# A change to a kernel

A Trainium2 kernel in raw Bass. Each change is traced through the code before it is run; then its result is given, and at the end why.

## The inputs

The reference program's inputs, by name, type and shape:

~~~text
L0_attn_hidden_states: float32 [4, 1024, 256]
L0_attn_Wq: float32 [256, 256]
L0_attn_bq: float32 [256]
L0_attn_Wk: float32 [256, 256]
L0_attn_bk: float32 [256]
L0_attn_Wv: float32 [256, 256]
L0_attn_bv: float32 [256]
L0_attn_Wo: float32 [256, 256]
L0_attn_bo: float32 [256]
L0_attn_emb_rel_k: float32 [1, 9, 16]
L0_attn_emb_rel_v: float32 [1, 9, 16]
L0_ffn_gate_w: float32 [256, 8]
L0_ffn_gate_b: float32 [8]
L0_ffn_w1: float32 [8, 256, 1024]
L0_ffn_w3: float32 [8, 256, 1024]
L0_ffn_w2: float32 [8, 1024, 256]
~~~

## The kernel

This version passes the check below. Parts that the changes do not touch are left out, as marked.

~~~python
import concourse.bass as bass
from concourse import mybir
from contextlib import ExitStack
F32 = mybir.dt.float32
BF16 = mybir.dt.bfloat16
F16 = mybir.dt.float16
ALU = mybir.AluOpType
ACT = mybir.ActivationFunctionType
AX = mybir.AxisListType
P = 128
NB, L, E = 4, 1024, 256
H, D = 16, 16
T = NB * L
NT = T // P
TB = L // P
KC = E // P
CH = 512
NC = T // CH
CT = CH // P
W = 4
NM = 2 * W + 1
HG = 4
# ... lines 23 to 25 left out
MROWS = 2
BW = P + 2 * W
X = 8
# ... lines 29 to 34 stand in the diff
EPS = 1e-5
Q_PLACES = ((0, 3, 1), (3, 6, 2), (4, 5, 1))
K_PLACES = ((2, 5, 1), (1, 6, 4), (0, 1, 1))
def after(eng, sem, value):
    if not (isinstance(value, int) and value <= 0):
        eng.wait_ge(sem, value)
def scratch(nc):
    def dram(name, shape, dt):
        return nc.dram_tensor(name, shape, dt, kind="Internal").ap()
    return dict(
        xn=dram("xn_rows", [T, E], F32),
        q=dram("q_rows", [T, E], F32),
        k=dram("k_rows", [W + T + W, E], F32),
        v=dram("v_rows", [W + T + W, E], F32),
# ... lines 49 to 58 stand in the diff
        def ps(name, shape, dt=F32):
            return ctx.enter_context(nc.psum_tensor("a_" + name, shape, dt))
        def sem(name):
            return ctx.enter_context(nc.semaphore("a_" + name))
# ... lines 63 to 76 left out
        xn = sb("xn", [P, CT, E])
        xnT = sb("xnT", [P, 2, KC, CH])
        qkT = sb("qkT", [P, 2 * KC, CH])
        rest = sb("rest", [P, 2 * KC, CH])
        logits = sb("logits", [P, NT, X])
# ... lines 82 to 86 left out
        pT = ps("pT", [P, 2, CH])
        pqk = ps("pqk", [P, 2 * KC, CH])
        pv = ps("pv", [P, 2, CH])
        w_in, const_ok, x_in = sem("w_in"), sem("const_ok"), sem("x_in")
        dchain, var_ok, std_ok, xn_ok = sem("dchain"), sem("var_ok"), sem("std_ok"), sem("xn_ok")
        tp_ok, xnT_ok, qk_ok, v_ok, qkT_ok = sem("tp_ok"), sem("xnT_ok"), sem("qk_ok"), sem("v_ok"), sem("qkT_ok")
        rows_ok, rel_ok, qrow_ok, krow_ok = sem("rows_ok"), sem("rel_ok"), sem("qrow_ok"), sem("krow_ok")
        v_out, rel_out, rest_ok, bias_ok = sem("v_out"), sem("rel_out"), sem("rest_ok"), sem("bias_ok")
        part_ok = [sem(f"part_ok{i}") for i in range(3)]
        st_xn, st_rows, st_v, st_pad = sem("st_xn"), sem("st_rows"), sem("st_v"), sem("st_pad")
        st_part = [sem(f"st_part{i}") for i in range(3)]
# ... lines 98 to 111 left out
        with nc.Block() as block:
            @block.sync
            def _(sp):
                sp.dma_start(xt[:], x_v[0]).then_inc(x_in, 16)
# ... lines 116 to 120 left out
                sp.dma_start(bvb[:], bv.rearrange("(o e) -> o e", o=1).broadcast_to([P, E])).then_inc(w_in, 16)
# ... lines 122 to 124 left out
                sp.dma_start(gw[:], gate_w.rearrange("(k p) e -> p k e", p=P)).then_inc(w_in, 16)
                sp.dma_start(gb[:], gate_b.rearrange("(o e) -> o e", o=1).broadcast_to([P, X])).then_inc(w_in, 16)
# ... lines 127 to 130 left out
                def put_xn(n):
                    sp.wait_ge(xn_ok, n + 1)
                    sp.dma_start(rows_view(dr["xn"])[n], xn[:]).then_inc(st_xn, 16)
                    if not isinstance(n, int) or n + 1 < NC:
                        sp.dma_start(xt[:], x_v[n + 1]).then_inc(x_in, 16)
                def put_part(n, b, u, p):
                    sp.wait_ge(part_ok[p], n + 1)
                    for a, (stack, (j0, j1, step)) in enumerate(((dr["sq"], Q_PLACES[p]), (dr["sk"], K_PLACES[p]))):
                        count = len(range(j0, j1, step))
                        for k in range(KC):
# ... lines 141 to 143 left out
                            sp.dma_start(rows[:, j0:j1:step, :], src.broadcast_to([P, count, CH])).then_inc(st_part[p], 16)
# ... lines 145 to 167 left out
            def _(pool):
                nc.gpsimd.memset(zpad[:], 0.0).then_inc(const_ok, 1)
                nc.gpsimd.memset(vx[:], 0.0).then_inc(const_ok, 1)
                pool.wait_ge(const_ok, 2)
                nc.gpsimd.memset(vx[:, :, :, D:D + 1], 1.0).then_inc(const_ok, 1)
                nc.gpsimd.memset(hmask[:], 1.0).then_inc(const_ok, 1)
                pool.wait_ge(const_ok, 4)
                nc.gpsimd.affine_select(out=hmask[:], in_=hmask[:], compare_op=ALU.is_ge, fill=0.0, base=0,
                                        pattern=[[-D, 8]], channel_multiplier=1).then_inc(const_ok, 1)
                pool.wait_ge(const_ok, 5)
                nc.gpsimd.affine_select(out=hmask[:], in_=hmask[:], compare_op=ALU.is_ge, fill=0.0, base=D - 1,
                                        pattern=[[D, 8]], channel_multiplier=-1).then_inc(const_ok, 1)
                pool.wait_ge(const_ok, 6)
                pool.wait_ge(w_in, 16 * N_LOAD)
                nc.gpsimd.tensor_tensor(rk[:], relk[:].rearrange("p (m o) -> p m o", o=1).broadcast_to([P, NM, 8]),
                                        hmask[:].rearrange("p (o h) -> p o h", o=1).broadcast_to([P, NM, 8]),
                                        ALU.mult).then_inc(const_ok, 1)
            @block.vector
            def _(dve):
# ... lines 187 to 251 left out
            def _(act):
# ... lines 253 to 260 left out
                def chunk(n, u, b):
# ... lines 262 to 266 left out
                    for a in range(2 * KC):
                        last = nc.scalar.activation(qkT[:, a, :], pqk[:, a, :], ACT.Identity,
                                                    bias=bcol[:, a // KC, a % KC:a % KC + 1],
                                                    scale=float(D) ** -0.5 if a < KC else 1.0)
# ... lines 271 to 273 left out
                    nc.scalar.copy(part[0][:], qkT[:]).then_inc(part_ok[0], 1)
# ... lines 275 to 289 left out
                    nc.scalar.copy(part[1][:], rest[:]).then_inc(part_ok[1], 1)
# ... lines 291 to 297 left out
            def _(pe):
# ... lines 299 to 341 left out
                    last.then_inc(rel_ok, 1)
                columns(0)
# ... lines 344 to 351 stand in the diff
    MLEAD = 9
    QUOTA = 52
    B1, B2, BP = 3, 3, 3
    with ExitStack() as ctx:
        def sb(name, shape, dt=F32):
            return ctx.enter_context(nc.sbuf_tensor("t_" + name, shape, dt))
        def ps(name, shape, dt=F32):
            return ctx.enter_context(nc.psum_tensor("t_" + name, shape, dt))
        def sem(name):
            return ctx.enter_context(nc.semaphore("t_" + name))
        def sems(name):
            return [sem(f"{name}{i}") for i in range(2)]
# ... lines 364 to 370 left out
        ma = sb("ma", [P, HG, TB])
        mb = sb("mb", [P, HG, TB])
# ... lines 373 to 385 stand in the diff
        s2 = ps("s2", [P, B2, CH])
        po = ps("po", [P, CH])
        misc = ps("misc", [P, CH])
        in1, in2, vin, ones_ok = sems("in1_"), sems("in2_"), sems("vin"), sem("ones_ok")
        zeros_ok, wsum_ok, wsum_in = sem("zeros_ok"), sem("wsum_ok"), sems("wsum_in")
        s1_ok, mx_ok, chain, mparts_ok, mt_ps_ok, mt_ok, m_in = (
            sem("s1_ok"), sem("mx_ok"), sem("chain"), sem("mparts_ok"), sem("mt_ps_ok"), sem("mt_ok"), sem("m_in"))
        s2_ok, exp_ok, pv_ok, ot_ok, otT_ok, oa_ok = (
            sem("s2_ok"), sem("exp_ok"), sem("pv_ok"), sem("ot_ok"), sem("otT_ok"), sem("oa_ok"))
# ... lines 395 to 404 left out
        def load_window(eng, t, u, came):
            eng.dma_start(qw[:, u, :], q_v[t]).then_inc(came[u], 16)
            eng.dma_start(kw[:, u, :], bass.AP(k_v[t].tensor, k_v[t].offset, [[E, P], [1, NM * E]])).then_inc(came[u], 16)
        q_v = dr["q"].rearrange("(n p) e -> n p e", p=P)
        k_v = dr["k"][0:T, :].rearrange("(n p) e -> n p e", p=P)
        with nc.Block() as block:
            @block.sync
            def _(sp):
                def load1(g, u):
                    for dst, src in ((q1, sq), (k1, sk)):
                        sp.dma_start(dst[0:ROWS, u], src[g]).then_inc(in1[u], 16)
                def load2(g, b, gg, u):
                    for dst, src in ((q2, sq), (k2, sk)):
                        sp.dma_start(dst[0:ROWS, u], src[g]).then_inc(in2[u], 16)
                    sp.dma_start(vx[:, u], vd[b, gg]).then_inc(vin[u], 16)
                def maximum(g, u):
                    sp.wait_ge(mt_ok, g + 1)
# ... lines 422 to 439 stand in the diff
                    if more1:
                        sp.wait_ge(s1_ok, XS * (g + 2))
# ... lines 442 to 450 left out
                with sp.Fori(0, NB - 2) as r:
                    for v in range(4):
                        step(4 * r + 2 + v, r + 1, v, v % 2)
                step(10, 3, 0, 0)
                step(11, 3, 1, 1)
# ... lines 456 to 467 stand in the diff
                        pool.wait_ge(win_early[u], 32 * (k + 1))
                    else:
                        pool.wait_ge(win_in[u], 32 * (k + 1 - (TB + 2) // 2))
                    after(pool, sum_ok, PIECES * (t - 1))
                    nc.gpsimd.tensor_tensor(prod[:, u], kw[:, u, :].rearrange("p (m e) -> p m e", m=NM),
                                            qw[:, u:u + 1, :].broadcast_to([P, NM, E]), ALU.mult).then_inc(mul_ok, 1)
                    if more:
                        pool.wait_ge(mul_ok, t + 1)
# ... lines 476 to 482 stand in the diff
                        pool.wait_ge(zero_out, 16 * N_ZERO)
                    if t % CT == 0:
# ... lines 485 to 490 stand in the diff
                            in_=xn[:, m % 2, t % CT, :], in_offset=None).then_inc(sent[m % 2], 16)
                load_rows(0)
# ... lines 493 to 501 left out
            def _(pe):
                def pass1(g, u, n):
                    h, i, half, bank = n // (2 * TB), n // 2 % TB, n % 2, turn(u, n, XS)
# ... lines 505 to 512 left out
                def pass2(g, u, n):
                    half, i, h, bank = n // (TB * HG), n // HG % TB, n % HG, turn(u, n, XS)
# ... lines 515 to 523 left out
                def values(g, u, k):
                    half, i = k // TB, k % TB
# ... lines 526 to 533 left out
                def output_rows(g, half, made):
                    pe.wait_ge(ot_ok, 2 * g + half + 1)
# ... lines 536 to 581 left out
            def _(dve):
# ... lines 583 to 585 left out
                first = [2, 3, 4, 6, 7]
# ... lines 587 to 602 left out
                def maxima(b, v):
# ... lines 604 to 623 left out
                    nc.vector.tensor_tensor(neg_v[:, b, v], mparts[:, 0], mparts[:, 1], ALU.add).then_inc(mparts_ok, 1)
# ... lines 625 to 643 left out
            def _(act):
                def copy_sums(g, half):
                    act.wait_ge(pv_ok, 2 * TB * g + TB * (half + 1))
                    after(act, otT_ok, 2 * g + half)
                    nc.scalar.copy(ot[:], po[:]).then_inc(ot_ok, 1)
                oa_v = oa[:].rearrange("p (b s i) (g h) v -> p b s g i h v", i=CT, s=2, h=HG)
                def keep_rows(b, v, half):
                    act.wait_ge(otT_ok, 2 * (NG // NB * b + v) + half + 1)
                    nc.scalar.copy(oa_v[:, b, half, v],
                                   misc[:].rearrange("p (i h v) -> p i h v", h=HG, v=VW)[:, :, :, 0:D + 1]).then_inc(oa_ok, 1)
                def keep_maximum(g):
                    act.wait_ge(mt_ps_ok, g + 1)
                    after(act, m_in, 16 * MROWS * g)
                    nc.scalar.copy(mt[:], misc[0:2 * HG * TB, 0:P // 2].bitcast(BF16)).then_inc(mt_ok, 1)
# ... lines 658 to 660 left out
                def sum_weights(i):
                    act.wait_ge(wsum_in[i % 2], 16 * (i // 2 + 1))
                    w = kw[:, i % 2, 0:KC * F]
                    nc.scalar.activation(w, w, ACT.Abs, accum_out=wsum[:, i:i + 1]).then_inc(wsum_ok, 1)
# ... lines 665 to 697 left out
                with act.Fori(1, NB - 1) as b:
                    exps(b, 0, (b - 1, final))
                    for v in range(1, final + 1):
                        exps(b, v, (b, v - 1))
                for v in range(final + 1):
# ... lines 703 to 709 stand in the diff
    def sem(name):
        return ctx.enter_context(nc.semaphore("r_" + name))
    KMAX = T // TS
    iota_k = sb("iota_k", [P, KMAX])
    iota_s = sb("iota_s", [P, NS])
    iota_i = sb("iota_i", [P, NS], I32)
# ... lines 716 to 720 left out
    first = sb("first", [P, 2, NT])
    hot = sb("hot", [P, 2, NT, X])
    rest = sb("rest", [P, NT, X])
    gap = sb("gap", [P, NT])
    eg = sb("eg", [P, NT])
    sg = sb("sg", [P, NT])
# ... lines 727 to 729 left out
    over = sb("over", [P, X, KMAX])
    slots = sb("slots", [P, X])
# ... lines 732 to 734 left out
    pick = sb("pick", [P, 2, NT, X])
    where = sb("where", [P, 2, NT])
    past = sb("past", [P, NS, X])
# ... lines 738 to 744 stand in the diff
        return a.rearrange("p (o e) -> p o e", o=1).broadcast_to([P, NT, X])
    @block.gpsimd
    def _(pool):
        count = [0]
        def then(ins):
            count[0] += 1
            ins.then_inc(made, 1)
            pool.wait_ge(made, count[0])
        then(nc.gpsimd.iota(iota_i[:], [[1, NS]], base=0, channel_multiplier=0))
        then(nc.gpsimd.memset(tri[:], 1.0))
        then(nc.gpsimd.memset(ones[:], 1.0))
        then(nc.gpsimd.affine_select(out=tri[:], in_=tri[:], compare_op=ALU.is_gt, fill=0.0, base=0,
# ... lines 757 to 762 stand in the diff
        def then(ins):
            count[0] += 1
            ins.then_inc(chain, 1)
            dve.wait_ge(chain, count[0])
        dve.wait_ge(made, CONST)
        dve.wait_ge(logits_ok, NC)
        then(nc.vector.tensor_scalar(iota_k[:], iota_i[:, 0:KMAX], float(TS), None, ALU.mult))
        for k, src in ((0, logits), (1, rest)):
            then(nc.vector.tensor_reduce(m[:, k, :], src[:], AX.X, ALU.max))
            then(nc.vector.tensor_tensor(eq[:], src[:], over_x(m[:, k, :]), ALU.is_equal))
            then(nc.vector.scalar_tensor_tensor(out=cand[:], in0=eq[:], scalar=-float(X), in1=over_n(iota_e[:]),
                                                op0=ALU.mult, op1=ALU.add))
            then(nc.vector.tensor_reduce(first[:, k, :], cand[:], AX.X, ALU.min))
            then(nc.vector.tensor_scalar_add(first[:, k, :], first[:, k, :], float(X)))
            then(nc.vector.tensor_tensor(hot[:, k], over_n(iota_e[:]), over_x(first[:, k, :]), ALU.is_equal))
            if k == 0:
                then(nc.vector.scalar_tensor_tensor(out=rest[:], in0=hot[:, 0], scalar=FAR, in1=logits[:],
                                                    op0=ALU.mult, op1=ALU.add))
        nc.vector.tensor_tensor(chosen[:], hot[:, 0], hot[:, 1], ALU.add).then_inc(chosen_ok, 1)
# ... lines 782 to 789 stand in the diff
        a, step = 0, 1
        while step < NT:
            then(nc.vector.tensor_copy(scan[:, 1 - a, 0:step, :], scan[:, a, 0:step, :]))
            then(nc.vector.tensor_tensor(scan[:, 1 - a, step:, :], scan[:, a, step:, :], scan[:, a, 0:NT - step, :], ALU.add))
            a, step = 1 - a, 2 * step
        then(nc.vector.tensor_tensor(over[:], scan[:, a, NT - 1, :].rearrange("p (e o) -> p e o", o=1).broadcast_to([P, X, KMAX]),
                                     iota_k[:].rearrange("p (o k) -> p o k", o=1).broadcast_to([P, X, KMAX]), ALU.is_gt))
        then(nc.vector.tensor_reduce(slots[:], over[:], AX.X, ALU.add))
# ... lines 798 to 816 left out
        nc.vector.tensor_copy(dst[:], where[:].rearrange("p k n -> p n k")).then_inc(dst_ok, 1)
    @block.scalar
    def _(act):
        act.wait_ge(gap_ok, 1)
        nc.scalar.activation(eg[:], gap[:], ACT.Exp).then_inc(eg_ok, 1)
    @block.tensor
    def _(pe):
        pe.wait_ge(made, CONST)
        pe.wait_ge(chosen_ok, 1)
        nc.tensor.matmul(pc, tri[:], chosen[:].rearrange("p n e -> p (n e)"), start=True, stop=True)
        nc.tensor.matmul(pt, ones[:], chosen[:].rearrange("p n e -> p (n e)"), start=True, stop=True).then_inc(count_ok, 1)
def finish_and_experts(nc, c, dr, x, Wo, bo, rel_v, band, oa, w1, w3, w2, table, iota_e, slot_expert, wsum):
    with ExitStack() as ctx:
        def sb(name, shape, dt=F32):
            return ctx.enter_context(nc.sbuf_tensor("e_" + name, shape, dt))
        def ps(name, shape, dt=F32):
            return ctx.enter_context(nc.psum_tensor("e_" + name, shape, dt))
        def sem(name):
            return ctx.enter_context(nc.semaphore("e_" + name))
        def sems(name):
            return [sem(f"{name}{i}") for i in range(2)]
        ST = TS // P
# ... lines 839 to 851 left out
        slot_is = sb("slot_is", [P, NS, X])
        picked = sb("picked", [P, NS, X])
# ... lines 854 to 860 stand in the diff
        hT = sb("hT", [P, FC, TS])
        y = sb("y", [P, 2, ST, E])
        px = ps("px", [P, KC, TS])
# ... lines 864 to 875 stand in the diff
        TSLOTS = NT
        wo = sb("wo", [P, KC, E])
# ... lines 878 to 895 left out
        on = sb("on", [P, 2, E])
# ... lines 897 to 899 left out
        c_in, set_ok, v_in = sem("c_in"), sem("set_ok"), sems("v_in")
        band_ok, e_ok, prod_ok, et_ps_ok, et_ok, rv_ok = (
            sem("band_ok"), sem("e_ok"), sem("prod_ok"), sem("et_ps_ok"), sem("et_ok"), sem("rv_ok"))
        chain, on_ok, on_ps_ok, ont_ok, att_ok, res_ok = (
            sem("chain"), sem("on_ok"), sem("on_ps_ok"), sem("ont_ok"), sem("att_ok"), sem("res_ok"))
        x_v = x.rearrange("(n p) e -> n p e", p=P)
        res = oa[:].rearrange("p n h v -> p n (h v)")[:, :, 0:E]
# ... lines 907 to 909 left out
        def slots(eng, body):
            for s in (0, 1, 2):
                body(s, s % 2, s // 2)
            with eng.Fori(1, TSLOTS // 2 - 2) as r:
                body(2 * r + 1, 1, r)
                body(2 * r + 2, 0, r + 1)
            for s in range(TSLOTS - 3, TSLOTS + 1):
                body(s, s % 2, s // 2)
            with eng.Fori(TSLOTS // 2, (NS - 3) // 2) as r:
                body(2 * r + 1, 1, r, tiles=False)
                body(2 * r + 2, 0, r + 1, tiles=False)
            for s in (NS - 2, NS - 1):
                body(s, s % 2, s // 2, tiles=False)
# ... lines 923 to 928 left out
        with nc.Block() as block:
            @block.sync
            def _(sp):
                def expert(s):
                    return sp.value_load(table[0:1, bass.ds(s, 1)], min_val=0, max_val=X - 1)
                def load(s, u):
                    sp.dma_start(xr[:, u], xs[s]).then_inc(x_in[u], 16)
                    sp.dma_start(w2s[:, u], w2[expert(s)].rearrange("(k p) f -> p k f", p=P)).then_inc(w_in[u], 16)
                def load_split(s, m):
                    after(sp, wl_ok, 2 * NPC * s - (NPC if m == 0 else 0))
                    sp.dma_start(ws[:, m], (w1, w3)[m][expert(s)].rearrange("(k p) f -> p k f", p=P)).then_inc(ws_in[m], 16)
                def slot(s, u, k, tiles=True):
                    if not isinstance(s, int) or 0 < s < NS - 1:
                        sp.wait_ge(y_ps, s)
                        load(s + 1, 1 - u)
                    if not isinstance(s, int) or s < NS - 2:
                        load_split(s + 2, 0)
                        load_split(s + 2, 1)
# ... lines 947 to 950 left out
                sp.dma_start(bob[:], bo.rearrange("(o e) -> o e", o=1).broadcast_to([P, E])).then_inc(c_in, 16)
                for m in range(NM):
                    r = m % M0 * H
                    sp.dma_start(rv[r:r + H, m // M0, :], rel_v[0, m:m + 1, :].broadcast_to([H, D])).then_inc(c_in, 16)
                load_split(1, 0)
                load_split(1, 1)
                load(1, 1)
                slots(sp, slot)
# ... lines 959 to 966 stand in the diff
                def products(t, u, k):
                    pool.wait_ge(v_in[u], 32 * (k + 1))
                    after(pool, res_ok, t - 1)
                    nc.gpsimd.tensor_tensor(xb[:, u, :], xt[:, u, :], bob[:], ALU.add)
                    after(pool, on_ok, t - 1)
                    nc.gpsimd.tensor_tensor(
                        prod[:, u].rearrange("p m (h d) -> p (m h) d", d=D),
                        vs[:, u].rearrange("p m (h d) -> p (m h) d", d=D),
                        e[:, u, :].rearrange("p (q o) -> p q o", o=1).broadcast_to([P, NM * H, D]),
                        ALU.mult).then_inc(prod_ok, 1)
                    if not isinstance(t, int) or t + 2 < NT:
                        pool.wait_ge(prod_ok, t + 1)
                        load_tile(t + 2, u)
                def slot(s, u, k, tiles=True):
                    tiles = tiles and not (isinstance(s, int) and s >= TSLOTS)
                    if tiles:
# ... lines 983 to 989 stand in the diff
                nc.gpsimd.memset(pick[:], 0.0).then_inc(set_ok, 1)
                pool.wait_ge(set_ok, 1)
# ... lines 992 to 1001 stand in the diff
                    pe.wait_ge(x_in[u], 16 * (k + 1))
                    after(pe, xl_ok, s)
                    for j in range(KC):
                        for i in range(ST):
                            last = nc.tensor.transpose(px[:, j, i * P:(i + 1) * P], xr[:, u, i, j * P:(j + 1) * P], c["ident"][:])
# ... lines 1007 to 1052 left out
                def slot(s, u, k, tiles=True):
                    first, final = isinstance(s, int) and s == 0, isinstance(s, int) and s == NS - 1
                    if first:
                        columns(0, 0, 0)
                    pe.wait_ge(xl_ok, s + 1)
                    pe.wait_ge(wl_ok, 2 * NPC * (s + 1))
                    for f in range(FC):
                        hidden(s, u, f)
                        if f == LAG:
                            pe.wait_ge(w_in[u], 16 * (k + 1))
                        if f >= LAG:
                            outputs(s, u, f - LAG)
                        elif not first:
                            outputs(s - 1, 1 - u, FC - LAG + f)
                        if f == FC - 3 and not final:
                            columns(s + 1, 1 - u, k + u)
                        stages(s, u, f, tiles, {0: [(row_columns, 1)], 2: [(project, 1), (exp_columns, 0)],
                                                5: [(relative, 0)]})
                    if final:
                        for f in range(FC - LAG, FC):
                            outputs(s, u, f)
                nc.tensor.transpose(px[0:2 * X, 0, 0:P], wsum[:], c["ident"][:]).then_inc(wt_ok, 1)
# ... lines 1075 to 1080 left out
            def _(act):
                def keep_columns(s, u):
                    act.wait_ge(xt_ps, s + 1)
                    nc.scalar.activation(xh[:, u], px[:], ACT.Copy, scale=XUP).then_inc(xt_ok, 1)
                def split_high(s, u, m, piece):
                    if piece == 0:
                        act.wait_ge(ws_in[m], 16 * (s + 1))
                    w = F // 2
                    k, cols = piece // 2, slice(piece % 2 * w, (piece % 2 + 1) * w)
                    nc.scalar.activation(wh[:, u, m, k, cols], ws[:, m, k, cols], ACT.Copy,
# ... lines 1091 to 1098 stand in the diff
                def keep_exp_columns(t, j):
                    act.wait_ge(et_ps_ok, t + 1)
                    nc.scalar.copy(eT0[:, j, :], pcol[:, 0, 0:P])
                    nc.scalar.copy(eT1[:, j, :], pcol[0:R1, 0, P:2 * P]).then_inc(et_ok, 1)
                def keep_row_columns(t, j):
                    act.wait_ge(on_ps_ok, t + 1)
                    nc.scalar.copy(onT[:, j], pcol[:, 1, :].rearrange("p (k t) -> p k t", k=KC)).then_inc(ont_ok, 1)
                def slot(s, u, k, tiles=True):
                    first, final = isinstance(s, int) and s == 0, isinstance(s, int) and s == NS - 1
                    if first:
                        nc.scalar.activation(band[:].rearrange("p n m h -> p (n m h)"),
                                             band[:].rearrange("p n m h -> p (n m h)"), ACT.Exp).then_inc(band_ok, 1)
                        act.wait_ge(band_ok, 1)
                        act.wait_ge(setup, SETUP)
                        keep_columns(0, 0)
                        for n in range(2 * NPC):
                            split_high(0, 0, n // NPC, n % NPC)
                    for f in range(FC):
                        act.wait_ge(a_ok, s * FC + f + 1)
                        after(act, h_ok, s * FC + f - 1)
                        nc.scalar.activation(sg[:, f % 2, :], pa[:, f % PA, 0, :], ACT.Silu,
                                             scale=down[:, 0, bass.ds(s, 1)]).then_inc(g_ok, 1)
                        if not final:
                            for n in SPLITS[f]:
                                split_high(s + 1, 1 - u, n // NPC, n % NPC)
                        if f == 0 and tiles and not (isinstance(s, int) and s >= TSLOTS):
                            take_exps(s, u)
                        if f == LAG - 1 and not first:
                            keep_outputs(s - 1, 1 - u, k if u else k - 1)
                        if f == FC - 2 and not final:
                            keep_columns(s + 1, 1 - u)
                        stages(s, u, f, tiles, {1: [(keep_row_columns, 1)], 3: [(keep_exp_columns, 0)]})
                    if final:
                        keep_outputs(s, u, k)
                slots(act, slot)
            @block.vector
            def _(dve):
# ... lines 1136 to 1151 left out
                def rows(t, j):
# ... lines 1153 to 1161 left out
                    nc.vector.tensor_tensor(on[:, j, :].rearrange("p (h d) -> p h d", d=D),
                                            o3[:].rearrange("p (h d) -> p h d", d=D),
                                            rz[:].rearrange("p (h o) -> p h o", o=1).broadcast_to([P, H, D]),
                                            ALU.mult).then_inc(on_ok, 1)
                def result(t, j):
                    dve.wait_ge(att_ok, t + 1)
                    nc.vector.tensor_tensor(res[:, t, :], prow[:, 1, :], xb[:, j, :], ALU.add).then_inc(res_ok, 1)
                def columns_low(s, u):
                    dve.wait_ge(xt_ok, s + 1)
                    nc.vector.scalar_tensor_tensor(out=xl[:, u], in0=px[:], scalar=XUP, in1=xh[:, u],
                                                   op0=ALU.mult, op1=ALU.subtract).then_inc(xl_ok, 1)
                def split_low(s, u, m, piece):
                    dve.wait_ge(wh_ok, 2 * NPC * s + NPC * m + piece + 1)
                    w = F // 2
# ... lines 1176 to 1184 stand in the diff
                        if not final:
                            for n in SPLITS[f]:
                                split_low(s + 1, 1 - u, n // NPC, n % NPC)
                        if f == FC - 2 and not final:
                            columns_low(s + 1, 1 - u)
                        stages(s, u, f, tiles, {
                            3: [(result, 1), (totals, 0)], 4: [(lambda t, j: window_sum(t, j, 0), 0)],
                            5: [(lambda t, j: window_sum(t, j, 1), 0)], 7: [(rows, 0)]})
                steps = [0]
                def then(ins):
                    steps[0] += 1
                    ins.then_inc(setup, 1)
                    dve.wait_ge(setup, steps[0])
# ... lines 1198 to 1217 left out
                nc.vector.tensor_reduce(hsel[:], pick[:], AX.X, ALU.add).then_inc(chain, 1)
                dve.wait_ge(chain, 1)
                dve.wait_ge(c_in, 16 * (2 + NM))
                for k, rows_in in ((0, P), (1, R1)):
                    last = nc.vector.tensor_tensor(
                        rvm[0:rows_in, k], rv[0:rows_in, k, :].rearrange("p (o d) -> p o d", o=1).broadcast_to([rows_in, H, D]),
# ... lines 1224 to 1278 stand in the diff
        with nc.Block() as block:
            @block.gpsimd
            def _(pool):
                count = [0]
                def then(ins):
                    count[0] += 1
                    ins.then_inc(made, 1)
                    pool.wait_ge(made, count[0])
                for m in (c["ident"], c["ident16"]):
                    then(nc.gpsimd.memset(m[:], 0.0))
                    then(nc.gpsimd.affine_select(out=m[:], in_=m[:], compare_op=ALU.not_equal, fill=1.0, base=0,
                                                 pattern=[[-1, P]], channel_multiplier=1))
                then(nc.gpsimd.memset(c["far"][:], FAR))
                then(nc.gpsimd.affine_select(out=c["far"][:], in_=c["far"][:], compare_op=ALU.is_ge, fill=0.0, base=0,
                                             pattern=[[1, BW]], channel_multiplier=-1))
                then(nc.gpsimd.affine_select(out=c["far"][:], in_=c["far"][:], compare_op=ALU.is_ge, fill=0.0, base=2 * W,
                                             pattern=[[-1, BW]], channel_multiplier=1))
                then(nc.gpsimd.memset(c["edge"][:], 0.0))
                first = c["edge"][:].rearrange("p (b i) m -> p b i m", i=TB)[:, :, 0, :]
                final = c["edge"][:].rearrange("p (b i) m -> p b i m", i=TB)[:, :, TB - 1, :]
                then(nc.gpsimd.affine_select(out=first, in_=first, compare_op=ALU.is_ge, fill=FAR, base=-W,
                                             pattern=[[0, NB], [1, NM]], channel_multiplier=1))
                then(nc.gpsimd.affine_select(out=final, in_=final, compare_op=ALU.is_ge, fill=FAR, base=P - 1 + W,
                                             pattern=[[0, NB], [-1, NM]], channel_multiplier=-1))
def build(nc, x, Wq, bq, Wk, bk, Wv, bv, Wo, bo, rel_k, rel_v, gate_w, gate_b, w1, w3, w2, out, stages=9):
    with ExitStack() as ctx:
        def sb(name, shape, dt=F32):
            return ctx.enter_context(nc.sbuf_tensor(name, shape, dt))
# ... lines 1307 to 1310 left out
        out = out.rearrange("b l e -> (b l) e")
        dr = scratch(nc)
        band = sb("band", [P, NT, NM, H])
# ... lines 1314 to 1320 stand in the diff
        wsum = sb("wsum", [P, 2 * X])
        constants(nc, c)
        with ExitStack() as early:
# ... lines 1324 to 1336 stand in the diff
def kernel(**inputs):
    import numpy as _np
# ... lines 1339 to 1350 left out
~~~

## The check

Each version is built for the chip and then run in the instruction-level simulator with its race detector on. The run must end, and the outputs must be finite and agree with the reference within bounds. A version can fail by a data race, a semaphore race, a deadlock, NaN or inf, wrong values, a read of memory that it has not written, or a refusal by the build. The simulator fills memory that was never written with NaN and refuses most reads of bytes that still belong to an earlier tile.

## Change 1, to the kernel above

~~~diff
--- before.py
+++ after.py
@@ -29,6 +29,7 @@
 F = 1024
 FC = F // P
 TS = 2 * P
+XE = E + 4
 NS = 2 * T // TS + X - 1
 N_ZERO = NS * TS // P // 6
 FAR = -1e30
@@ -49,10 +50,10 @@
         vx=dram("vx_rows", [T, H * VW], F32),
         sq=dram("q_stack", [NB, H // HG, HG, ROWS, L], BF16),
         sk=dram("k_stack", [NB, H // HG, HG, ROWS, L], BF16),
-        xs=dram("slot_rows", [NS * TS, E], F32),
-        ys=dram("slot_outputs", [NS * TS, E], F32),
+        xs=dram("slot_rows", [NS * TS, XE], F32),
+        moe=dram("expert_sums", [T + P, E], F32),
     )
-def norm_and_project(nc, c, dr, x, Wq, bq, Wk, bk, Wv, bv, rel_k, gate_w, gate_b, band, dst, gates, table, iota_e, slot_expert):
+def norm_and_project(nc, c, dr, x, Wq, bq, Wk, bk, Wv, bv, rel_k, gate_w, gate_b, band, dst, meta, spare, table, iota_e, slot_expert):
     with ExitStack() as ctx:
         def sb(name, shape, dt=F32):
             return ctx.enter_context(nc.sbuf_tensor("a_" + name, shape, dt))
@@ -344,8 +345,8 @@
                 pe.wait_ge(w_in, 16 * N_LOAD)
                 pe.wait_ge(const_ok, 7)
                 chunks(pe, chunk)
-            route(nc, block, ctx, logits, rel_out, pT, dst, gates, table, iota_e, slot_expert)
-def attention(nc, c, dr, band, bmax, neg, oa, dst, w1, w3, wsum):
+            route(nc, block, ctx, logits, rel_out, pT, dst, meta, spare, table, iota_e, slot_expert)
+def attention(nc, c, dr, band, bmax, neg, oa, dst, meta, spare, w1, w3, wsum):
     XS = 2 * TB * HG
     PIECES = 3
     HF = XS // X
@@ -373,13 +374,14 @@
         mparts = sb("mparts", [P, 4, HG, TB], BF16)
         mt = sb("mt", [2 * HG * TB, P], BF16)
         ot = sb("ot", [P, CH])
-        zero = sb("zero", [P, 1, E])
-        xn = sb("xn", [P, 2, CT, E])
+        zero = sb("zero", [P, 1, XE])
+        xn = sb("xn", [P, 2, CT, XE])
         qw = sb("qw", [P, 2, E])
         kw = sb("kw", [P, 2, NM * E])
         prod = sb("prod", [P, 2, NM, H * D])
         dot = sb("dot", [P, NM * H])
         xn_in, sent, zero_ok, zero_out = sems("xn_in"), sems("sent"), sem("zero_ok"), sem("zero_out")
+        sums_out, meta_ok = sem("sums_out"), sem("meta_ok")
         win_early, win_in = sems("win_early"), sems("win_in")
         mul_ok, sum_ok, band_ok, bmax_ok = sem("mul_ok"), sem("sum_ok"), sem("band_ok"), sem("bmax_ok")
         s1 = ps("s1", [P, B1, CH])
@@ -422,18 +424,20 @@
                     for j in range(MROWS):
                         sp.dma_start(q2[ROWS + j:ROWS + j + 1, u].rearrange("o h (i t) -> o (h i) t", t=P),
                                      mt[j * HG * TB:(j + 1) * HG * TB, :]).then_inc(m_in, 16)
-                zeros = dr["xs"].rearrange("(z p r) e -> z p r e", p=P, r=6)
+                zeros = dr["xs"].rearrange("(z r p) e -> z p r e", p=P, r=6)
                 load1(0, 0)
                 load_window(sp, 0, 0, win_early)
                 load_window(sp, 1, 1, win_early)
                 load2(0, 0, 0, 0)
                 load1(1, 1)
-                sp.wait_ge(zero_ok, 1)
+                sp.wait_ge(zero_ok, 2)
                 for t in range(2, TB + 2):
                     sp.wait_ge(mul_ok, t - 1)
                     load_window(sp, t, t % 2, win_early)
                     for z in range((t - 2) * N_ZERO // TB, (t - 1) * N_ZERO // TB):
-                        sp.dma_start(zeros[z], zero[:].broadcast_to([P, 6, E])).then_inc(zero_out, 16)
+                        sp.dma_start(zeros[z], zero[:].broadcast_to([P, 6, XE])).then_inc(zero_out, 16)
+                sums = dr["moe"].rearrange("(n p) e -> p n e", p=P)
+                sp.dma_start(sums, zero[:, :, 0:E].broadcast_to([P, NT + 1, E])).then_inc(sums_out, 16)
                 maximum(0, 0)
                 load2(1, 0, 1, 1)
                 def step(g, b2, g2, u, more1=True, more2=True):
@@ -456,12 +460,15 @@
                 step(12, 3, 2, 0)
                 step(13, 3, 3, 1, more1=False)
                 step(14, 0, 0, 0, more1=False, more2=False)
+                sp.wait_ge(sums_out, 16)
             @block.gpsimd
             def _(pool):
                 for u in range(2):
                     nc.gpsimd.memset(k2[ROWS:ROWS + MROWS, u], 1.0).then_inc(ones_ok, 1)
                 pool.wait_ge(ones_ok, 2)
                 nc.gpsimd.memset(zero[:], 0.0).then_inc(zero_ok, 1)
+                pool.wait_ge(zero_ok, 1)
+                nc.gpsimd.tensor_copy(zero[:, 0, E:E + 1], spare[:]).then_inc(zero_ok, 1)
                 xn_v = dr["xn"].rearrange("(c i p) e -> c p i e", p=P, i=CT)
                 def window_products(t, u, k, more=True):
                     if t < TB + 2:
@@ -476,7 +483,8 @@
                         load_window(pool, t + 2, u, win_in)
                 def load_rows(m):
                     after(pool, sent[m % 2], 2 * CT * 16 * (m // 2))
-                    pool.dma_start(xn[:, m % 2], xn_v[m]).then_inc(xn_in[m % 2], 16)
+                    pool.dma_start(xn[:, m % 2, :, 0:E], xn_v[m]).then_inc(xn_in[m % 2], 16)
+                    nc.gpsimd.tensor_copy(xn[:, m % 2, :, E:XE], meta[:, m * CT:(m + 1) * CT, :]).then_inc(meta_ok, 1)
                 def send(t):
                     m = t // CT
                     if t == 0:
@@ -485,6 +493,7 @@
                         if 1 < m + 1 < NC:
                             load_rows(m + 1)
                         pool.wait_ge(xn_in[m % 2], 16 * (m // 2 + 1))
+                        pool.wait_ge(meta_ok, m + 1)
                     for k in range(2):
                         nc.gpsimd.indirect_dma_start(
                             out=dr["xs"], out_offset=bass.IndirectOffsetOnAxis(ap=dst[:, t, k:k + 1], axis=0),
@@ -703,7 +712,7 @@
                     exps(NB - 1, v, (NB - 1, v - 1) if v else (NB - 2, final))
                 copy_sums(NG - 1, 1)
                 keep_rows(NB - 1, final, 1)
-def route(nc, block, ctx, logits, logits_ok, psum, dst, gates, table, iota_e, slot_expert):
+def route(nc, block, ctx, logits, logits_ok, psum, dst, meta, spare, table, iota_e, slot_expert):
     I32 = mybir.dt.int32
     def sb(name, shape, dt=F32):
         return ctx.enter_context(nc.sbuf_tensor("r_" + name, shape, dt))
@@ -738,7 +747,8 @@
     pc, pt = psum[:, 0, 0:NT * X], psum[:, 1, 0:NT * X]
     made, chain, gap_ok, eg_ok, chosen_ok, count_ok, dst_ok = (
         sem("made"), sem("chain"), sem("gap_ok"), sem("eg_ok"), sem("chosen_ok"), sem("count_ok"), sem("dst_ok"))
-    CONST = 6
+    iota_t = sb("iota_t", [P, NT + 1], I32)
+    CONST = 9
     def over_x(a):
         return a.rearrange("p (n o) -> p n o", o=1).broadcast_to([P, NT, X])
     def over_n(a):
@@ -757,6 +767,9 @@
                                      pattern=[[1, P]], channel_multiplier=-1))
         then(nc.gpsimd.tensor_copy(iota_s[:], iota_i[:]))
         then(nc.gpsimd.tensor_copy(iota_e[:], iota_i[:, 0:X]))
+        then(nc.gpsimd.iota(iota_t[:], [[P, NT + 1]], base=0, channel_multiplier=1))
+        then(nc.gpsimd.tensor_copy(meta[:, :, 0], iota_t[:, 0:NT]))
+        then(nc.gpsimd.tensor_copy(spare[:], iota_t[:, NT:NT + 1]))
     @block.vector
     def _(dve):
         count = [0]
@@ -782,8 +795,10 @@
         nc.vector.tensor_tensor(gap[:], m[:, 1, :], m[:, 0, :], ALU.subtract).then_inc(gap_ok, 1)
         dve.wait_ge(eg_ok, 1)
         then(nc.vector.tensor_scalar_add(sg[:], eg[:], 1.0))
-        then(nc.vector.reciprocal(gates[:, :, 0], sg[:]))
-        then(nc.vector.tensor_tensor(gates[:, :, 1], eg[:], gates[:, :, 0], ALU.mult))
+        then(nc.vector.tensor_copy(meta[:, :, 3], first[:, 0, :]))
+        then(nc.vector.reciprocal(rest[:, :, 0], sg[:]))
+        then(nc.vector.tensor_tensor(meta[:, :, 1], eg[:], rest[:, :, 0], ALU.mult))
+        then(nc.vector.tensor_tensor(meta[:, :, 2], rest[:, :, 0], meta[:, :, 1], ALU.subtract))
         dve.wait_ge(count_ok, 1)
         nc.vector.tensor_copy(total[:], pt.rearrange("p (n e) -> p n e", e=X))
         then(nc.vector.tensor_copy(scan[:, 0], pt.rearrange("p (n e) -> p n e", e=X)))
@@ -854,7 +869,11 @@
         slot_bound = sb("slot_bound", [P, 2, NS])
         up = sb("up", [P, 2, NS])
         down = sb("down", [P, 2, NS])
-        xr = sb("xr", [P, 2, ST, E])
+        xr = sb("xr", [P, 2, ST, XE])
+        mine = sb("mine", [P, 2, ST])
+        share = sb("share", [P, 2, ST])
+        gate = sb("gate", [P, 2, ST])
+        token = sb("token", [P, 2, ST], mybir.dt.int32)
         xh = sb("xh", [P, 2, KC, TS], F16)
         xl = sb("xl", [P, 2, KC, TS], F16)
         sg = sb("sg", [P, 2, TS])
@@ -864,12 +883,12 @@
         pa = ps("pa", [P, PA, 2, TS])
         py = ps("py", [P, ST, CH])
         w_in, x_in, y_out = sems("w_in"), sems("x_in"), sems("y_out")
+        row_ok, gate_ok = sem("row_ok"), sem("gate_ok")
         xt_ps, xt_ok, a_ok, g_ok, h_ok, y_ps, y_ok = (
             sem("xt_ps"), sem("xt_ok"), sem("a_ok"), sem("g_ok"), sem("h_ok"), sem("y_ps"), sem("y_ok"))
         ws_in, wh_ok, wl_ok, xl_ok, setup, ones_ok, wt_ok, wb_ok = (
             sems("ws_in"), sem("wh_ok"), sem("wl_ok"), sem("xl_ok"), sem("setup"), sem("ones_ok"), sem("wt_ok"), sem("wb_ok"))
         xs = dr["xs"].rearrange("(s i p) e -> s p i e", p=P, i=ST)
-        ys = dr["ys"].rearrange("(s i p) e -> s p i e", p=P, i=ST)
         M0 = P // H
         R1 = (NM - M0) * H
         SETUP = 11
@@ -959,8 +978,16 @@
             @block.gpsimd
             def _(pool):
                 def put(s, u, k):
+                    pool.wait_ge(gate_ok, s + 1)
                     pool.wait_ge(y_ok, s + 1)
-                    pool.dma_start(ys[s], y[:, u]).then_inc(y_out[u], 16)
+                    if not isinstance(s, int) or s > 0:
+                        pool.wait_ge(y_out[1 - u], 32 * (k + u))
+                    for i in range(ST):
+                        if i > 0:
+                            pool.wait_ge(y_out[u], 32 * k + 16 * i)
+                        nc.gpsimd.indirect_dma_start(
+                            out=dr["moe"], out_offset=bass.IndirectOffsetOnAxis(ap=token[:, u, i:i + 1], axis=0),
+                            in_=y[:, u, i, :], in_offset=None, compute_op=ALU.add).then_inc(y_out[u], 16)
                 def load_tile(t, u):
                     pool.dma_start(vs[:, u].rearrange("p m e -> p (m e)"), windows(t)).then_inc(v_in[u], 16)
                     pool.dma_start(xt[:, u, :], x_v[t]).then_inc(v_in[u], 16)
@@ -983,7 +1010,7 @@
                         pool.wait_ge(e_ok, s + 1)
                         products(s, u, k)
                     if not isinstance(s, int) or s > 0:
-                        put(s - 1, 1 - u, k)
+                        put(s - 1, 1 - u, k if u else k - 1)
                 nc.gpsimd.memset(ones[:], 1.0).then_inc(ones_ok, 1)
                 load_tile(0, 0)
                 load_tile(1, 1)
@@ -992,10 +1019,11 @@
                 nc.gpsimd.affine_select(out=pick[:], in_=pick[:], compare_op=ALU.not_equal, fill=1.0, base=0,
                                         pattern=[[-1, H], [-H, M0]], channel_multiplier=1).then_inc(set_ok, 1)
                 pool.wait_ge(c_in, 16 * (2 + NM))
-                slots(pool, slot)
-                put(NS - 1, (NS - 1) % 2, 0)
-                pool.wait_ge(y_out[0], 16 * ((NS + 1) // 2))
-                pool.wait_ge(y_out[1], 16 * (NS // 2))
+                for s in range(NS):
+                    slot(s, s % 2, s // 2, tiles=s < TSLOTS)
+                put(NS - 1, (NS - 1) % 2, (NS - 1) // 2)
+                pool.wait_ge(y_out[0], 32 * ((NS + 1) // 2))
+                pool.wait_ge(y_out[1], 32 * (NS // 2))
             @block.tensor
             def _(pe):
                 def columns(s, u, k):
@@ -1091,8 +1119,11 @@
                                          scale=up[:, m, bass.ds(s, 1)]).then_inc(wh_ok, 1)
                 def keep_outputs(s, u, k):
                     act.wait_ge(y_ps, s + 1)
-                    after(act, y_out[u], 16 * k)
-                    nc.scalar.copy(y[:, u], py[:, :, 0:E]).then_inc(y_ok, 1)
+                    act.wait_ge(gate_ok, s + 1)
+                    after(act, y_out[u], 32 * k)
+                    for i in range(ST):
+                        last = nc.scalar.activation(y[:, u, i], py[:, i, 0:E], ACT.Copy, scale=gate[:, u, i:i + 1])
+                    last.then_inc(y_ok, 1)
                 def take_exps(t, u):
                     after(act, on_ok, t - 1)
                     nc.scalar.copy(e[:, u], band[:, t].rearrange("p m h -> p (m h)")).then_inc(e_ok, 1)
@@ -1176,9 +1207,21 @@
                     k, cols = piece // 2, slice(piece % 2 * w, (piece % 2 + 1) * w)
                     nc.vector.scalar_tensor_tensor(out=wl[:, u, m, k, cols], in0=ws[:, m, k, cols], scalar=up[:, m, bass.ds(s, 1)],
                                                    in1=wh[:, u, m, k, cols], op0=ALU.mult, op1=ALU.subtract).then_inc(wl_ok, 1)
+                def rows_of(s, u, k):
+                    dve.wait_ge(x_in[u], 16 * (k + 1))
+                    after(dve, y_out[u], 32 * k)
+                    nc.vector.tensor_copy(token[:, u], xr[:, u, :, E])
+                    nc.vector.tensor_scalar(mine[:, u], xr[:, u, :, E + 3], slot_expert[:, bass.ds(s, 1)], None,
+                                            ALU.is_equal).then_inc(row_ok, 1)
+                    dve.wait_ge(row_ok, 2 * s + 1)
+                    nc.vector.tensor_tensor(share[:, u], mine[:, u], xr[:, u, :, E + 2], ALU.mult).then_inc(row_ok, 1)
+                    dve.wait_ge(row_ok, 2 * s + 2)
+                    nc.vector.tensor_tensor(gate[:, u], share[:, u], xr[:, u, :, E + 1], ALU.add).then_inc(gate_ok, 1)
                 def slot(s, u, k, tiles=True):
                     first, final = isinstance(s, int) and s == 0, isinstance(s, int) and s == NS - 1
                     for f in range(FC):
+                        if f == 2:
+                            rows_of(s, u, k)
                         dve.wait_ge(g_ok, s * FC + f + 1)
                         nc.vector.scalar_tensor_tensor(out=hT[:, f, :], in0=pa[:, f % PA, 1, :], scalar=down[:, 1, bass.ds(s, 1)],
                                                        in1=sg[:, f % 2, :], op0=ALU.mult, op1=ALU.mult).then_inc(h_ok, 1)
@@ -1224,55 +1267,33 @@
                         hsel[0:rows_in, :].rearrange("p (h o) -> p h o", o=1).broadcast_to([rows_in, H, D]), ALU.mult)
                 last.then_inc(chain, 1)
                 slots(dve, slot)
-def combine(nc, c, dr, dst, gates, res, out):
-    I32 = mybir.dt.int32
+def combine(nc, dr, res, out):
     with ExitStack() as ctx:
         def sb(name, shape, dt=F32):
             return ctx.enter_context(nc.sbuf_tensor("c_" + name, shape, dt))
         def sem(name):
             return ctx.enter_context(nc.semaphore("c_" + name))
-        BUF = 4
-        y = sb("y", [P, BUF, 2, E])
-        half = sb("half", [P, BUF, E])
-        o = sb("o", [P, BUF, E])
-        y_in, part_ok, o_ok, o_out = (
-            [sem(f"y_in{i}") for i in range(BUF)], sem("part_ok"), sem("o_ok"), [sem(f"o_out{i}") for i in range(BUF)])
-        out_v = out.rearrange("(n p) e -> n p e", p=P)
+        y = sb("y", [P, NC, CT, E])
+        o = sb("o", [P, NC, CT, E])
+        y_in, o_ok, o_out = [sem(f"y_in{i}") for i in range(NC)], sem("o_ok"), sem("o_out")
+        y_v = dr["moe"][0:T, :].rearrange("(n i p) e -> n p i e", p=P, i=CT)
+        out_v = out.rearrange("(n i p) e -> n p i e", p=P, i=CT)
         with nc.Block() as block:
-            @block.gpsimd
-            def _(pool):
-                for t in range(NT):
-                    u = t % BUF
-                    after(pool, o_ok, t - BUF + 1)
-                    for k in range(2):
-                        nc.gpsimd.indirect_dma_start(
-                            out=y[:, u, k, :], out_offset=None, in_=dr["ys"],
-                            in_offset=bass.IndirectOffsetOnAxis(ap=dst[:, t, k:k + 1], axis=0)).then_inc(y_in[u], 16)
-            def tiles(eng, body):
-                for u in range(BUF):
-                    body(u, u, 0)
-                with eng.Fori(1, NT // BUF) as r:
-                    for u in range(BUF):
-                        body(BUF * r + u, u, r)
+            @block.sync
+            def _(sp):
+                for n in range(NC):
+                    sp.dma_start(y[:, n], y_v[n]).then_inc(y_in[n], 16)
             @block.vector
             def _(dve):
-                def weigh(t, u, r):
-                    dve.wait_ge(y_in[u], 32 * (r + 1))
-                    after(dve, o_out[u], 16 * r)
-                    nc.vector.scalar_tensor_tensor(out=half[:, u, :], in0=y[:, u, 0, :], scalar=gates[:, t, 0:1],
-                                                   in1=res[:, t, :], op0=ALU.mult, op1=ALU.add).then_inc(part_ok, 1)
-                    dve.wait_ge(part_ok, t + 1)
-                    nc.vector.scalar_tensor_tensor(out=o[:, u, :], in0=y[:, u, 1, :], scalar=gates[:, t, 1:2],
-                                                   in1=half[:, u, :], op0=ALU.mult, op1=ALU.add).then_inc(o_ok, 1)
-                tiles(dve, weigh)
-            @block.sync
-            def _(sp):
-                def store(t, u, r):
-                    sp.wait_ge(o_ok, t + 1)
-                    sp.dma_start(out_v[t], o[:, u, :]).then_inc(o_out[u], 16)
-                tiles(sp, store)
-                for u in range(BUF):
-                    sp.wait_ge(o_out[u], 16 * NT // BUF)
+                for n in range(NC):
+                    dve.wait_ge(y_in[n], 16)
+                    nc.vector.tensor_tensor(o[:, n], y[:, n], res[:, n * CT:(n + 1) * CT, :], ALU.add).then_inc(o_ok, 1)
+            @block.scalar
+            def _(act):
+                for n in range(NC):
+                    act.wait_ge(o_ok, n + 1)
+                    act.dma_start(out_v[n], o[:, n]).then_inc(o_out, 16)
+                act.wait_ge(o_out, 16 * NC)
 def constants(nc, c):
     with ExitStack() as ctx:
         made = ctx.enter_context(nc.semaphore("const_made"))
@@ -1314,7 +1335,8 @@
         neg = sb("neg", [P, NT, H])
         oa = sb("oa", [P, NT, H, D + 1])
         dst = sb("dst", [P, NT, 2], mybir.dt.int32)
-        gates = sb("gates", [P, NT, 2])
+        meta = sb("meta", [P, NT, 4])
+        spare = sb("spare", [P, 1])
         table = sb("table", [1, NS], mybir.dt.int32)
         slot_expert = sb("slot_expert", [P, NS])
         iota_e = sb("iota_e", [P, X])
@@ -1324,13 +1346,13 @@
             def sb_early(name, shape, dt=F32):
                 return early.enter_context(nc.sbuf_tensor(name, shape, dt))
             bmax = sb_early("bmax", [P, NT, H])
-            norm_and_project(nc, c, dr, x, Wq, bq, Wk, bk, Wv, bv, rel_k, gate_w, gate_b, band, dst, gates, table, iota_e, slot_expert)
+            norm_and_project(nc, c, dr, x, Wq, bq, Wk, bk, Wv, bv, rel_k, gate_w, gate_b, band, dst, meta, spare, table, iota_e, slot_expert)
             if stages < 2: return
             if stages == 2: return
-            attention(nc, c, dr, band, bmax, neg, oa, dst, w1, w3, wsum)
+            attention(nc, c, dr, band, bmax, neg, oa, dst, meta, spare, w1, w3, wsum)
             if stages < 4: return
         finish_and_experts(nc, c, dr, x, Wo, bo, rel_v, band, oa, w1, w3, w2, table, iota_e, slot_expert, wsum)
-        combine(nc, c, dr, dst, gates, oa[:].rearrange("p n h v -> p n (h v)")[:, :, 0:E], out)
+        combine(nc, dr, oa[:].rearrange("p n h v -> p n (h v)")[:, :, 0:E], out)
 _INS = ['L0_attn_hidden_states', 'L0_attn_Wq', 'L0_attn_bq', 'L0_attn_Wk', 'L0_attn_bk', 'L0_attn_Wv', 'L0_attn_bv',
         'L0_attn_Wo', 'L0_attn_bo', 'L0_attn_emb_rel_k', 'L0_attn_emb_rel_v', 'L0_ffn_gate_w', 'L0_ffn_gate_b',
         'L0_ffn_w1', 'L0_ffn_w3', 'L0_ffn_w2']
~~~

### Trace

1. Hunks in order.
- Constants and scratch: XE = 260. `xs` becomes [9984, 260]. `ys` goes. `moe` [4224, 256] comes.
- Signatures: `gates` gives way to `meta` and `spare`.
- attention: `zero` is [P,1,260] and `xn` [P,2,4,260], with new sems `sums_out` and `meta_ok`. The `zeros` view is now `(z r p)`, the wait is `zero_ok` 2, and one DMA zeroes `moe`.
- Pool in attention: copies `spare` into `zero` and `meta` into `xn`.
- route: `iota_t`, CONST = 9, and `meta` columns 0 to 3.
- experts: `xr` widened; `mine`, `share`, `gate`, `token`, `row_ok`, `gate_ok` added. `put` becomes two accumulating scatters, the Pool loop is unrolled, `keep_outputs` scales, and DVE gains `rows_of`.
- combine: rewritten over 8 chunks. build: `meta` and `spare` allocated.

2. route constants. The Pool `then` calls are iota, memset, memset, affine_select, tensor_copy, tensor_copy = 6, plus 3 new = 9, so CONST agrees. `iota_t[p,n]` = 128n + p for n = 0..32, so column 32 gives `spare` = 4096 + p. `meta[:, n, 0]` = 128n + p is the token row in the `(c i p)` order used by `xn_v`.

3. route on DVE. `first[:,0,:]` holds min(cand) + 8, the index of the top expert, as a float. `rest[:,:,0]` = 1/(1+eg) = g0, `meta1` = eg·g0 = g1, `meta2` = g0 − g1. Is `rest` still needed when it is overwritten? Its printed reader is the k = 1 pass, finished through `then`. Lines 798 to 816 are left out; no printed line there reads it. Each dependent pair is separated by `dve.wait_ge(chain, count[0])`. Pool's `meta` column 0 is ordered by `dve.wait_ge(made, CONST)` and is disjoint in any case.

4. The zero fill. 9984 = 13·6·128, so `(z r p)` with r = 6 fits N_ZERO = 13. Row (6z+r)·128 + p receives token 4096 + p and three zeros. Pool's memset raises `zero_ok` to 1, Pool waits for 1, and the copy raises it to 2. SP waits for 2 before any read. The `moe` fill uses `zero[:, :, 0:E]`, which excludes column 256, and 33·128 = 4224 rows match `(n p)`. SP ends with `sp.wait_ge(sums_out, 16)`, so `moe` is zero before the expert block. `xs` scatters still wait `zero_out` 16·13.

5. `load_rows`. Can the `meta` copy overwrite a row still being sent? m = 2 uses buffer 0 after `sent[0]` ≥ 2·4·16·1 = 128, and group m = 0 makes 8 sends of 16 = 128. The same `after` stands ahead of both the DMA and the copy. DMA columns 0:256 and copy columns 256:260 are disjoint. `meta_ok` at group m needs m+1. The call for m+1 inside `send` starts at m = 1, so `load_rows(1)` must stand in left-out lines; its `xn_in` wait at m = 1 already needs it. At the last group m = 7 the count is 8. The scatter source and `xs` rows are both 260 wide.

6. `xr` load. `xs` as `(s i p) e -> s p i e` gives [P,2,260], matching `xr[:, u]`. PE transposes read columns 0..255 only.
Is the new DVE reader of `xr` protected against SP's next load? `load(s+1, 1-u)` follows `sp.wait_ge(y_ps, s)`, meaning slot s−1 outputs are done. Those consume hT f = 7 of slot s−1, issued on DVE after `rows_of(s-1)` at f = 2. The Trainium skill's TensorE page gives DVE a strict FIFO queue, so the reads precede that `h_ok` increment. First reuse: load(2,0) needs `y_ps` ≥ 1, which needs h of slot 0, after `rows_of(0)`. Ordered.

7. `rows_of` values. Columns: E token, E+3 first expert, E+2 g0−g1, E+1 g1. gate = (first == slot_expert)·(g0−g1) + g1, hence g0 for the first choice and g1 for the second. A padding row gives 0·(0 or 1) + 0 = 0 on y = 0. `row_ok` rises twice per slot: waits 2s+1 then 2s+2, at s = 0: 1, 2; at s = 38: 77, 78. `share` and `gate` each wait for their input. The fp32 to int32 copy holds exact integers. `token` has no increment of its own, but `gate_ok` sits on a later instruction of the same FIFO engine.

8. `token` and `gate` reuse. `after(dve, y_out[u], 32 * k)`: at s = 2, k = 1, it needs 32 = both scatters of slot 0. At s = 17, k = 8, 256. At s = 38, k = 19, 608. Each put adds 2·16, and even slots 0..36 are 19. ACT reads `gate` before `y_ok`, which precedes the put, so that reader is covered too. Could a later put satisfy this wait early? put(s) needs `gate_ok` ≥ s+1, produced after the wait.

9. `put` order. For u = 1, s = 2k+1: even slots finished = k+1, and `32*(k+u)` = 32(k+1). For u = 0: odd slots finished = k, value 32k. Then i = 1 waits 32k+16. So every accumulate starts after the previous one's full count, which the DMA page demands for accumulates on the same bytes. The accumulating DMA is issued from GpSimd, the only allowed generator. Duplicates within one DMA would lose an addend. A 128-row piece belongs to one expert and a token chooses it once. Padding tokens are 4096 + p, one per partition, since 128 divides every block; maximum 4223 < 4224. Indices are unique and in bounds.

10. Arguments. Pool slot s calls put(s−1, 1−u, k if u else k−1): s = 1 → k' = 0; s = 2 → 0; s = 38 → 18. The last put has k = 19. Final waits: 32·20 = 640 for 20 even slots, 32·19 = 608 for 19 odd. `keep_outputs` waits 32k' for two-slot-old puts, and `y` is rewritten only after them.

11. Is there a cycle? DVE slot s, f = 2 waits put(s−2), in Pool slot s−1. That put needs `y_ok` ≥ s−1 from ACT slot s−1 at f = LAG−1, which needs PE outputs of slot s−2 completed within slot s−1 and DVE h up to those f. Pool's products(s−1) before it needs `e_ok` ≥ s (ACT slot s−1, f = 0) and `res_ok` ≥ s−2 (tile s−3, DVE slot s−2). All lie before DVE slot s. In Pool slot s, products(s) comes before put(s−1), so DVE's f = 4 window sum is not held behind it. No loop closes.

12. Unrolled Pool loop: tiles for s < 32, the same set that `slots` plus the `TSLOTS` test gave. s and k are integers, as `load_tile(0, 0)` already used.

13. ACT scaling: PSUM input, fp32 SBUF output, [P,1] scale pointer, as existing Copy activations with `up`. `y_ok` sits on the second piece of a FIFO engine.

14. combine. `moe[0:T]` as `(n i p)` matches res tile n·4+i. Sources have separate `y_in`, o chunks are separate, and `o_out` is waited only in full, 128. SBUF is 64 KiB there beside `oa` (34816 B) and `band` (18432 B), with the expert tiles released. Removed waits guarded only removed buffers. Elsewhere growth is a few hundred bytes.

15. Weighing. No fault was found. The riskiest accesses are the accumulating scatters into `moe`, closed by `pool.wait_ge(y_out[1 - u], 32 * (k + u))` and `pool.wait_ge(y_out[u], 32 * k + 16 * i)`. Next is the DVE read of `xr`, closed through `h_ok` and `y_ps`. Remaining doubt lies in left-out lines. The forecast is a pass.

Verdict before the run: it passes the check (chance of passing: 83 in 100).

### Result

The version passed the check. It also gave the right result on a Trainium2 chip.

## Why change 1 passed

A near version failed with a data race:

~~~text
RaceCondition: Single-core race (core 0)
READ(expert_sums) without proper synchronization with prior op WRITE(expert_sums) that updates e_y_out1 to 176, but this READ only waited on e_y_out1 >= 160. Both are SDMA packets (numbered per (queue, engine) ring, over the whole run, in the order their producers registered them): prior is packet #168 on SWDGE queue 0 (qPoolDynamic) engine 15; current is packet #169 on SWDGE queue 0 (qPoolDynamic) engine 15: same ring (engine 15), but no packet from #168 up to (not including) #169 carries DMB, and a bit on the later packet itself orders nothing before it. Remedy: DMB on the earlier packet (or [cut]
[cut]
~~~

From that version to this one:

~~~diff
--- before.py
+++ after.py
@@ -984,4 +984,6 @@
                         pool.wait_ge(y_out[1 - u], 32 * (k + u))
                     for i in range(ST):
+                        if i > 0:
+                            pool.wait_ge(y_out[u], 32 * k + 16 * i)
                         nc.gpsimd.indirect_dma_start(
                             out=dr["moe"], out_offset=bass.IndirectOffsetOnAxis(ap=token[:, u, i:i + 1], axis=0),
~~~

The easiest place to break is `put`, which now issues two accumulating scatters per slot into one tensor, `dr["moe"]`. The DMA page decides the case. An accumulate reads its destination and writes it later, nothing holds the bytes in between, and one queue or engine does not order a DMA's read or write after an earlier DMA's write. The full semaphore count does.

The line `pool.wait_ge(y_out[u], 32 * k + 16 * i)` orders the second piece behind the first. Without it, the near version's message fits `u = 1`, `k = 5`, slot 11. Pool had last waited for 160 on `y_out[1]`, in the put of slot 10 through `32 * (k + u)`. The first scatter of slot 11 raises the count to 176, and the second reads `expert_sums` without waiting for it. With the line, it waits for 32·5 + 16 = 176.

An expert's real tokens are distinct, so the bytes shared inside a slot are likely the padding rows 4096 + p, built from `iota_t` column `NT` and copied through `spare`. They receive zeros, and `dr["moe"][0:T, :]` never reads them. Across slots, a token's two experts do share a row, and `pool.wait_ge(y_out[1 - u], 32 * (k + u))` orders those adds. A version without that wait was not run.

The trace in hindsight. The forecast was right. Step 9 decided it: it worked out both waits of `put` and tied them to the rule that an accumulate starts only after the previous one's full count. The near version's 160 and 176 match its formula 32k + 16 at k = 5. The recount agrees on CONST 9, 39 slots, 13 zero fills, final counts 640 and 608, and highest row 4223. The pass settles the simulator doubts about a cycle in step 11 and about buffer reuse in steps 6 and 8. Step 5 on `load_rows(1)` and step 3 on later readers of `rest` leaned on left-out lines. Step 9 did not note that pieces of one slot can meet only in the spare rows.

To carry over. When plain stores become accumulating scatters into one shared tensor, check that each scatter waits for the full semaphore count of the one before it, including between pieces of the same slot, since issue from one queue does not order a read or a write after an earlier write.
